# A change to a kernel

A Trainium2 kernel in raw Bass. Each change is traced through the code before it is run; then its result is given, and at the end why.

## The inputs

From the reference program:

~~~python
kernel_name = 'mk_early_fusion_d1_tok_img768_r4_c4f79b'
~~~

The reference program's inputs, by name, type and shape:

~~~text
x: float32 [4, 3, 96, 96]
txt: float32 [4, 512, 192]
L0_tok_curve: int32 [256, 2]
L0_tok_proj_w: float32 [192, 3]
L0_tok_proj_b: float32 [192]
L0_attn_Wq: float32 [192, 768]
L0_attn_Wk: float32 [192, 768]
L0_attn_Wv: float32 [192, 384]
L0_attn_Wg: float32 [192, 384]
L0_attn_Wo: float32 [384, 192]
L0_attn_gn_weight: float32 [384]
L0_attn_gn_bias: float32 [384]
L0_ffn_P: float32 [8, 192, 16]
L0_ffn_C: float32 [8, 64, 16]
L0_ffn_W1: float32 [8, 64, 16, 32]
L0_ffn_b1: float32 [8, 64, 32]
L0_ffn_W2: float32 [8, 64, 32, 16]
L0_ffn_b2: float32 [8, 64, 16]
L0_ffn_G1: float32 [128, 64]
L0_ffn_g1b: float32 [64]
L0_ffn_G2: float32 [64, 192]
L0_ffn_g2b: float32 [192]
~~~

## The kernel

This version passes the check below. Parts that the changes do not touch are left out, as marked.

~~~python
from contextlib import ExitStack
import concourse.bass as bass
from concourse import mybir
F32 = mybir.dt.float32
BF16 = mybir.dt.bfloat16
I32 = mybir.dt.int32
ALU = mybir.AluOpType
ACT = mybir.ActivationFunctionType
AXX = mybir.AxisListType.X
P = 128
B, CIN, IMG = 4, 3, 96
NPATCH, TXT, D = 256, 512, 192
D2 = D - P
T = NPATCH + TXT
CH = T // P
TILES = B * CH
PAIRS = TILES // 2
H, DQK, DV = 6, 128, 64
# ... lines 19 to 21 left out
S, R, M, TOPK, HID, GH = 8, 16, 64, 4, 32, 64
BLK = 512
NBLK = B * T // BLK
NIT = NBLK * 4
LEAD = 5
LENT = 1
RING = 16
GROUPS = NIT * 8
JBANK, PBANK, TBANK, WBANK, YBANK = 2, 3, 4, 5, 7
TAKEN = -2.0 ** 100
# ... lines 32 to 35 left out
def fused_layer(nc, t):
# ... lines 37 to 41 left out
    w_rows = nc.dram_tensor("w_rows", (2, M, NBLK, 2, BLK), F32, kind="Internal").ap()
    with ExitStack() as ctx:
        def alloc(stack, name, shape, dt=F32):
            return stack.enter_context(nc.sbuf_tensor(name, shape, dt))
        def sb(name, shape, dt=F32):
            return alloc(ctx, name, shape, dt)
        def sem(name):
            return ctx.enter_context(nc.semaphore(name))
        h = sb("h", [P, TILES, D])
        ident = sb("ident", [P, P])
        act_carrier = sb("act_carrier", [P, 1])
        halves = sb("halves", [P, P])
        stats = sb("stats", [P, TILES, 6])
        mean = sb("mean", [P, TILES])
        rstd = sb("rstd", [P, TILES])
        shift = sb("shift", [P, TILES])
        gns = sb("gns", [P, TILES, VP, 6])
        lns = sb("lns", [P, 4, TILES])
        zT = sb("zT", [P, B * T])
        cblk = sb("cblk", [P, S * M])
        pw = sb("pw", [P, 2, P])
        wo = sb("wo", [P, VP, D])
        gnw = sb("gnw", [P, VP])
        gnb = sb("gnb", [P, VP])
        gmv = sb("gmv", [P, B, VP, 2])
        gm = sb("gm", [P, 2, VP, 2])
        gtmp = sb("gtmp", [P, 6, 2, VP])
        gscale = sb("gscale", [P, B, VP])
        gbias = sb("gbias", [P, B, VP])
# ... lines 71 to 77 stand in the diff
            gate_a = alloc(region, "gate_a", [P, HALF, VP, P])
        with ExitStack() as region:
            x2 = alloc(region, "x2", [P, 4, D])
            sc = alloc(region, "sc", [P, S, M + 4])
            mr = alloc(region, "mr", [P, S, M + 4])
            wr = alloc(region, "wr", [P, 2, P])
            g2 = alloc(region, "g2", [GH + 1, D])
            zr = alloc(region, "zr", [P, BLK])
            zp = alloc(region, "zp", [P, 3, BLK], BF16)
            g1 = alloc(region, "g1", [P, 2, GH])
            g1b = alloc(region, "g1b", [GH, 8])
            alloc(region, "spare", [P, 888])
            x2T = alloc(region, "x2T", [P, 2, BLK])
            wT_even = alloc(region, "wT_even", [P, 4, BLK])
            dist = alloc(region, "dist", [P, S * M + S * TOPK])
            wn = alloc(region, "wn", [P, S, M])
            wp = alloc(region, "wp", [P, 3, 2, P], BF16)
            uT = x2T[0:GH + 1, 0, :]
        gap_a = ctx.enter_context(nc.sbuf_tensor("region_a", [P, 2 * HALF * VP * P], F32))
        with ExitStack() as region:
# ... lines 98 to 104 stand in the diff
            w1f = alloc(region, "w1f", [P, M * HID])
            w1p = alloc(region, "w1p", [P, 3, M * HID], BF16)
            b1f = alloc(region, "b1f", [P, P])
            b1p = alloc(region, "b1p", [P, 3, P], BF16)
# ... lines 109 to 135 left out
        with ExitStack() as region:
# ... lines 137 to 141 left out
            b2w = alloc(region, "b2w", [P, S, 32])
            sel = alloc(region, "sel", [P, 2, P], BF16)
            zq = (ring[:, 8:13, :].rearrange("p a n -> p (a n)").bitcast(BF16)[:, 0:9 * BLK]
# ... lines 145 to 147 left out
        ps = ctx.enter_context(nc.psum_tensor("ps", [P, 8 * 512], F32))
        def bank(n, a=0, b=512, p0=0, p1=P):
            return ps[p0:p1, n * 512 + a:n * 512 + b]
        block = ctx.enter_context(nc.Block())
        names = ("zeroed ld_img ld_text ld_row ld_col ld_wblk ld_q ld_k ld_vg ld_rope0 ld_rope1 ld_small ld_osc fill_set ld_mid ld_late ld_sel ld_w1 ld_scr0 ld_scr1 st_w1 st_z hot seen picked_s pix_t pixt_s img image "
                 "st1 st2 ln_var ln_std ln_done xn_d xn_t xn_e "
                 "q_full k_full v_full g_full rq rk aq ak v_out g_out turned kept sc m st_full st_out at_full o_out dchain "
                 "gn_in gn_m gn_dev gn_v gn_var gn_std gn_done yn yn_dve ones yg_e yg_o yg_t wo_s res "
                 "x2_d x2_t x2_e z_s z_e z_hi z_r z_mid z_lo b_hi b_r b_mid "
                 "w_stored r_stored zst_ld wst_ld spread0 spread1 spread2 spread3 w2_lo w2_hi s_full s_copied t_full wT_done "
                 "t_top t_mr p_dist e_done n_done p_em p_w hi_done r_done mid_done lo_done "
                 "duo_full duo_gelu duo_w duo_done two_full two_gelu two_done tri_full tri_gelu tri_done "
                 "second_done y_kept u_full u_done o_full "
                 "ready w1_lo fin_h stored").split()
        s = {n: sem(n) for n in names}
        lent = "t_mr p_dist p_w lo_done p_em n_done".split()
        def sums_before(k):
            return 2 * (k - k // CH)
        def attention_over(eng):
            eng.wait_ge(s["o_out"], TILES)
            eng.wait_ge(s["g_out"], TILES)
            eng.wait_ge(s["st_out"], sums_before(PAIRS))
        def gates_of(tile):
            blk, col = divmod(tile, 4)
# ... lines 172 to 177 stand in the diff
        def gated(a, b):
            half = a // HALF
            return (gate_a, gate_b)[half][:, a - half * HALF:b - half * HALF, :, :]
        def place(g):
# ... lines 182 to 195 left out
        def _(sp):
# ... lines 197 to 228 left out
            sp.dma_start(w_parts[:, :, :, :, :, 3, :].rearrange("a j t r m n -> (a j t r m) n").bitcast(F32),
                         t["zeros"].to_broadcast([S * M // 2, B * T // 2])).then_inc(s["zeroed"], 16)
# ... lines 231 to 234 left out
            def store_z(blk):
                sp.wait_ge(s["z_lo"], blk + 1)
                sp.dma_start(z_parts[:, :, blk * BLK:blk * BLK + BLK].rearrange("k p n -> p k n"),
                             z_parts_of(blk)).then_inc(s["st_z"], 16)
            def store_rows(tile):
                sp.wait_ge(s["wT_done"], tile + 1)
                blk, col = divmod(tile, 4)
                for jj in range(2):
                    sp.dma_start(w_rows[:, :, blk, jj, col * P:col * P + P].rearrange("a m n -> m a n"),
                                 gates_of(tile)[M * jj:M * jj + M, 1:4:2, :]).then_inc(s["r_stored"], 16)
            def store_gates(tile):
# ... lines 246 to 252 stand in the diff
                    sp.wait_ge(s["two_full"], 16 * (m - 1))
                if a == 0:
                    sp.wait_ge(s["st_z"], 16 * blk + 16)
                for n, k in enumerate((0, 0, 1, 0, 2, 1)):
                    sp.dma_start(zst[R * n:R * n + R, m % 2, :, :],
                                 z_parts[k, a * (4 * R):a * (4 * R) + 4 * R, blk * BLK:blk * BLK + BLK]
                                 .rearrange("(j r) n -> r j n", r=R)).then_inc(s["zst_ld"], 16)
            def load_gates(i):
                _, _, blk, a, kt = place(8 * i)
                sp.wait_ge(s["w_stored"], 48 * min(TILES, 4 * blk + 4))
                if i >= 2:
                    sp.wait_ge(s["duo_w"], 8 * (i - 1))
                v = [w_parts[a, j, kt, :, :, :, blk * BLK:blk * BLK + BLK].rearrange("r m k n -> (r m k) n") for j in range(2)]
# ... lines 266 to 273 left out
            def spread(g):
# ... lines 275 to 280 left out
                sp.dma_start(wbc[:, g % 4, :, :].rearrange("p j n -> p (j n)"),
                             w_rows[a, m:m + 4, blk, :, :].rearrange("m j n -> m (j n)")
                             .rearrange("(o m) n -> o m n", o=1).to_broadcast([HID, 4, 2 * BLK])).then_inc(s[f"spread{g % 4}"], 16)
# ... lines 284 to 296 left out
            sp.wait_ge(s["aq"], TILES)
            sp.wait_ge(s["ak"], TILES)
# ... lines 299 to 308 left out
            store_rows(3)
            store_gates(3)
# ... lines 311 to 320 left out
            store_rows(4)
            store_gates(4)
            for g in range(GROUPS):
                i, n = divmod(g, 8)
                tile = i + LEAD
# ... lines 326 to 334 left out
                    load_z(i // 2 + 1)
                if n == 5 and i % 4 == 1 and i > 1:
                    store_out(i // 4 - 1)
                if n == 6 and i in (1, 2, 3):
# ... lines 339 to 348 stand in the diff
        def _(pe):
            def keep_warm(n, to):
                for _ in range(n):
                    pe.matmul(bank(to), vn[:, 0, 0:2, :].rearrange("p e v -> p (e v)"),
# ... lines 353 to 357 left out
            for n in range(2):
                for k in range(3):
                    mm = pe.matmul(bank(3 * n + k, 0, 384), row_hot[:, n * P:n * P + P],
                                   xim[:, 384 * k:384 * k + 384], start=True, stop=True)
                mm.then_inc(s["seen"], 1)
# ... lines 363 to 378 left out
            def xn_turn(k):
                pe.wait_ge(s["xn_d"], k + 1)
                for n in range(3):
                    mm = pe.transpose(bank(7, n * P, n * P + P), xn[:, n, :], ident[:, :])
                mm.then_inc(s["xn_t"], 1)
# ... lines 384 to 388 left out
            def rest(to, step, k, col, n):
                for a in range(0, n, 512):
                    w = min(512, n - a)
                    for x in range(2):
                        mm = pe.matmul(bank(to + step * x + a // 512, 0, w), xnT[D2 * x:D2 * x + D2, k % 2, 2, :],
# ... lines 394 to 414 left out
            def gates(k):
# ... lines 416 to 421 left out
                for g in range(VP):
                    col = 2 * QK + HV + g * P
                    for x in range(2):
                        mm = pe.matmul(bank(2 + x, g * P, g * P + P), wcat[D2 * x:D2 * x + D2, 1, col:col + P],
                                       xnT[D2 * x:D2 * x + D2, k % 2, 2, :], start=False, stop=True,
                                       skip_group_check=True)
                mm.then_inc(s["g_full"], 1)
            def turn(k, x):
# ... lines 430 to 436 left out
                for kind in range(2):
                    for e in range(H):
                        col = 4 * 512 + (kind * H + e) * P
                        mm = pe.transpose(ps[:, col:col + P], t1[:, 2 * x + kind, e, :], ident[:, :])
                mm.then_inc(s["turned"], 1)
            def heads(k, x):
                pe.wait_ge(s["kept"], 2 * k + 2)
                for e in range(H):
                    col = 4 * 512 + (x * H + e) * P
                    mm = pe.matmul(ps[:, col:col + P], qkT[:, x, H + e, :], qkT[:, x, e, :], start=True, stop=True)
                mm.then_inc(s["sc"], 1)
            def sums(k, x):
                pe.wait_ge(s["v_out"], 2 * k + 2)
                pe.wait_ge(s["m"], 2 * k + 2)
                for e in range(H):
                    o = bank(4 + x, 384 + e * DV, 448 + e * DV) if e < 2 else bank(6, x * 256 + (e - 2) * DV, x * 256 + (e - 1) * DV)
                    mm = pe.matmul(o, t1[:, 2 * x + 1, e, :], vn[:, x, e, :], start=True, stop=True)
                mm.then_inc(s["st_full"], 1)
            def outputs(k, x):
# ... lines 456 to 458 left out
                for g in range(VP):
                    for part in range(2 if k % CH else 1):
                        for e in range(2):
                            o = bank(4 + x, g * P, g * P + P, e * DV, e * DV + DV)
                            if part == 0:
                                mm = pe.matmul(o, vn[:, x, 2 * g + e, :], pT[:, x, 2 * g + e, :], start=True,
                                               stop=(k % CH == 0))
                            else:
                                mm = pe.matmul(o, state[:, k % 2, x, 2 * g + e, :], qkT[:, x, 2 * g + e, :],
                                               start=False, stop=True)
                mm.then_inc(s["at_full"], 1)
# ... lines 470 to 478 left out
            def wo_pair(k, to):
# ... lines 480 to 486 left out
                for x in range(2):
                    for g in range(VP):
                        mm = pe.matmul(bank(to, x * D, x * D + D), v[:, x, g, :], wo[:, g, :], start=(g == 0),
                                       stop=(g == VP - 1))
                mm.then_inc(s["wo_s"], 1)
            def turn_x2(k, to):
                pe.wait_ge(s["x2_d"], k + 1)
                for x in range(2):
                    n = 2 * (k % 2) + x
                    pe.transpose(bank(to, x * P, x * P + P), x2[:, n, 0:P], ident[:, :])
                    mm = pe.transpose(bank(to, 256 + x * P, 256 + x * P + P, 0, D2), x2[:, n, P:D], ident[:, :])
                mm.then_inc(s["x2_t"], 1)
            def project_z(blk, to):
                pe.wait_ge(s["x2_e"], 2 * blk + 2)
                pe.matmul(bank(to), pw[:, 0, :], x2T[:, 0, :], start=True, stop=False)
                pe.matmul(bank(to), pw[0:D2, 1, :], x2T[0:D2, 1, :], start=False, stop=True).then_inc(s["z_s"], 1)
            def scores(tile, to):
                mm = pe.matmul(bank(to), zT[:, tile * P:tile * P + P], cblk[:, :], start=True, stop=True)
                mm.then_inc(s["s_full"], 1)
            def turn_gates(tile, to):
                pe.wait_ge(s["p_w"], LENT + tile + 1)
                for g in range(4):
                    mm = pe.transpose(bank(to, g * P, g * P + P),
                                      wn[:, 2 * g:2 * g + 2, :].rearrange("p s m -> p (s m)"), ident[:, :])
                mm.then_inc(s["t_full"], 1)
# ... lines 512 to 514 left out
            for k in range(PAIRS):
# ... lines 516 to 534 left out
                if k == 11:
                    pe.wait_ge(s["wT_done"], 2)
# ... lines 537 to 551 left out
                if k == 10:
                    pe.wait_ge(s["s_copied"], 2)
                    wo_pair(3, 7)
                if k == 11:
                    pe.wait_ge(s["s_copied"], 3)
# ... lines 557 to 573 left out
                if k + 1 < PAIRS:
# ... lines 575 to 578 left out
                    if k == 9:
                        pe.wait_ge(s["s_copied"], 1)
                    if k == 10:
                        pe.wait_ge(s["wT_done"], 1)
# ... lines 583 to 591 left out
            pe.wait_ge(s["v_out"], TILES)
# ... lines 593 to 605 left out
            pe.wait_ge(s["g_out"], TILES)
# ... lines 607 to 615 left out
            pe.wait_ge(s["wT_done"], 3)
            turn_gates(3, 1)
            pe.wait_ge(s["z_e"], 2)
            pe.wait_ge(s["s_copied"], 4)
# ... lines 620 to 634 left out
            pe.wait_ge(s["s_copied"], 5)
            pe.wait_ge(s["wT_done"], 4)
# ... lines 637 to 640 left out
            def first(g, j):
                i, n, blk, a, kt = place(g)
                to = (0, 1, JBANK, TBANK)[j]
# ... lines 644 to 665 left out
            def duo_gates(g):
# ... lines 667 to 673 left out
                for j in range(2):
                    q = 32 * ((n // 2 + j) % 4)
                    mm = pe.matmul(bank(WBANK + j), sel[q:q + 32, n % 2, :], wst[q:q + 32, i % 2, j, :],
                                   start=True, stop=True)
                mm.then_inc(s["duo_w"], 1)
            def second(g):
                i, n, blk, a, kt = place(g)
                if n == 0:
                    pe.wait_ge(s["w2_lo"], 16 * (i + 1))
                if n == 4:
                    pe.wait_ge(s["w2_hi"], 16 * (i + 1))
                if n == 0 and kt == 0:
                    pe.wait_ge(s["wT_done"], max(LEAD, 4 * blk + 4))
                    if g > 0:
                        pe.wait_ge(s["y_kept"], g // 16)
                    rows = wT_odd if blk % 2 else wT_even
                    for j in range(4):
                        pe.matmul(bank(YBANK, 0, 512, 32 * j, 32 * j + 32), b2w[:, 4 * a + j, :],
                                  rows[:, 2 * a + j // 2, :], start=True, stop=False, skip_group_check=True)
                pe.wait_ge(s["duo_done"], g + 1)
                pe.wait_ge(s["two_done"], g + 1)
                pe.wait_ge(s["tri_done"], g + 1)
                for j in range(4):
                    mm = pe.matmul(bank(YBANK, 0, 512, 32 * j, 32 * j + 32), w2cur[:, n, j, :],
                                   ring[:, (4 * g + j) % RING, :],
                                   start=False, stop=(n == 7 and kt == 1), skip_group_check=True)
                mm.then_inc(s["second_done"], 1)
# ... lines 701 to 707 stand in the diff
                pe.wait_ge(s["u_done"], blk + 1)
                if 2 * blk + half > 0:
                    pe.wait_ge(s["fin_h"], 2 * blk + half)
                for n in range(2):
                    col = (2 * half + n) * P
                    mm = pe.matmul(bank(to, n * D, n * D + D), uT[:, col:col + P], g2[:, :], start=True, stop=True)
                mm.then_inc(s["o_full"], 1)
            scores(LEAD, PBANK)
            duo_firsts(0)
            duo_gates(0)
            tri_first(0)
            two_first(0)
            for g in range(GROUPS):
# ... lines 721 to 728 stand in the diff
                        turn_x2(2 * i + 5, PBANK)
                    if n == 2:
                        project_z(i + 2, PBANK)
# ... lines 732 to 749 stand in the diff
                        first_final(i // 4 - 1, PBANK)
                    if n == 2:
                        second_final(i // 4 - 1, 0, PBANK)
                    if n == 3:
                        second_final(i // 4 - 1, 1, PBANK)
                if g + 1 < GROUPS:
                    duo_gates(g + 1)
# ... lines 757 to 762 stand in the diff
            pe.wait_ge(s["duo_done"], GROUPS)
            second_final(NBLK - 1, 0, WBANK)
            second_final(NBLK - 1, 1, WBANK + 1)
        @block.scalar
        def _(act):
            act.wait_ge(s["fill_set"], 1)
            act.activation(act_carrier[:, :], act_carrier[:, :], ACT.Sqrt)
            def pix_out(n):
                act.wait_ge(s["pix_t"], n + 1)
                act.copy(pixT[:, n, :], bank(6 + n, 0, P, 0, B * CIN + 1)).then_inc(s["pixt_s"], 1)
            def image_out(m, n, k):
                act.wait_ge(s["img"], m)
                act.copy(h[:, 12 * k + 2 * n:12 * k + 2 * n + 2, :],
# ... lines 776 to 785 left out
            def xn_out(k):
# ... lines 787 to 789 left out
                act.copy(xnT[:, k % 2, :, :], bank(7, 0, 3 * P).rearrange("p (x n) -> p x n", x=3)).then_inc(s["xn_e"], 1)
            def keep(k, x):
# ... lines 792 to 794 left out
                act.copy(qkT[:, x, :, :].rearrange("p h n -> p (h n)"), ps[:, 4 * 512:4 * 512 + 2 * QK]).then_inc(s["kept"], 1)
# ... lines 796 to 798 left out
            def normed(bb, half):
                act.wait_ge(s["gn_done"], bb + 1)
                for x in range(2):
                    b = 2 * bb + x
                    first = 12 * bb + 6 * half + x
                    for g in range(VP):
                        v = outs(first, first + 5, 2)[:, :, g, :]
                        mm = act.activation(v, v, ACT.Identity, bias=gbias[:, b, g:g + 1], scale=gscale[:, b, g:g + 1])
                mm.then_inc(s["yn"], 1)
            def x2_make(k, n):
# ... lines 809 to 811 left out
                for x in range(2):
                    tile = 2 * k + x
                    mm = act.activation(x2[:, 2 * (k % 2) + x, :], h[:, tile, :], ACT.Identity,
                                        bias=shift[:, tile:tile + 1], scale=rstd[:, tile:tile + 1])
                mm.then_inc(s["x2_d"], 1)
            def x2_out(k, at):
# ... lines 818 to 821 left out
                act.copy(x2T[:, 0, col:col + 2 * P], bank(at, 0, 2 * P))
                act.copy(x2T[0:D2, 1, col:col + 2 * P], bank(at, 2 * P, 4 * P, 0, D2)).then_inc(s["x2_e"], 1)
            def z_out(blk, at):
                act.wait_ge(s["z_s"], blk + 1)
                act.copy(zT[:, blk * BLK:blk * BLK + BLK], bank(at)).then_inc(s["z_e"], 1)
            def z_high(blk):
                act.wait_ge(s["z_e"], blk + 1)
                if 0 < blk < NBLK:
                    act.wait_ge(s["st_z"], 16 * blk)
                act.copy(z_parts_of(blk)[:, 0, :], zT[:, blk * BLK:blk * BLK + BLK]).then_inc(s["z_hi"], 1)
            def z_mid(blk):
                act.wait_ge(s["z_r"], blk + 1)
                act.copy(z_parts_of(blk)[:, 1, :], zr[:, :]).then_inc(s["z_mid"], 1)
            def copy_scores(tile, at):
                act.wait_ge(s["s_full"], tile + 1)
# ... lines 837 to 842 stand in the diff
            def keep_gates(tile, at):
                act.wait_ge(s["t_full"], tile + 1)
                if tile >= 8:
                    act.wait_ge(s["r_stored"], 32 * (tile - 7))
                    act.wait_ge(s["lo_done"], LENT + tile - 7)
                act.copy(gates_of(tile), bank(at).rearrange("p (g n) -> p g n", g=4)).then_inc(s["wT_done"], 1)
            ln_root(1, 0, 4)
            xn_out(0)
            ln_root(2, 4, TILES)
            act.activation(act_carrier[:, :], ident[:, 0:1], ACT.Silu)
            for k in range(PAIRS):
# ... lines 854 to 859 left out
                if k == 11:
                    keep_gates(1, 7)
                if p >= 0:
                    keep(p, 1)
                if k == 1:
                    act.wait_ge(s["ld_w1"], 32)
                    act.copy(w1p[:, 0, :], w1f[:, :])
                    act.copy(b1p[:, 0, :], b1f[:, :]).then_inc(s["b_hi"], 1)
                if k == 3:
                    act.wait_ge(s["b_r"], 1)
                    act.copy(w1p[:, 1, :], w1f[:, :])
                    act.copy(b1p[:, 1, :], b1f[:, :]).then_inc(s["b_mid"], 1)
# ... lines 872 to 905 left out
            keep_gates(2, 1)
            exps(3)
# ... lines 908 to 917 left out
            keep_gates(3, 1)
# ... lines 919 to 923 left out
            exps(4)
            act.activation(act_carrier[:, :], ident[:, 0:1], ACT.Gelu_apprx_tanh)
            z_out(2, 7)
            z_high(2)
            z_mid(2)
# ... lines 929 to 935 stand in the diff
                if blk > 0:
                    act.wait_ge(s["o_full"], 2 * blk)
                act.activation(uT[0:GH, :], bank(at, 0, 512, 0, GH), ACT.Gelu_apprx_tanh,
                               bias=g1b[:, 0:1]).then_inc(s["u_done"], 1)
            copy_scores(LEAD, PBANK)
            for g in range(GROUPS):
                i, n = divmod(g, 8)
                slot = (4 * g) % RING
                tile = i + LEAD
# ... lines 945 to 952 stand in the diff
                act.activation(ring[:, slot + 3, :], bank(TBANK), ACT.Gelu_apprx_tanh).then_inc(s["tri_gelu"], 1)
                act.wait_ge(s["two_full"], g + 1)
                act.activation(bank(JBANK), bank(JBANK), ACT.Gelu_apprx_tanh).then_inc(s["two_gelu"], 1)
                if i in (1, 2, 3):
                    if n == 0:
                        x2_out(2 * i + 4, PBANK)
                    if n == 1:
                        x2_out(2 * i + 5, PBANK)
                    if n == 2:
                        z_out(i + 2, PBANK)
                        z_high(i + 2)
                    if n == 4:
# ... lines 965 to 972 stand in the diff
                    copy_scores(tile + 1, PBANK)
            keep_y(2 * NBLK - 1)
            final_gelu(NBLK - 1, PBANK)
        @block.vector
        def _(dve):
            links = [0]
            def link(ins):
                links[0] += 1
                ins.then_inc(s["dchain"], 1)
# ... lines 982 to 987 left out
            for n in range(2):
                ins = dve.tensor_scalar(col_hot[:, n, :], iota_x[:, :], curve_f[:, n, 0:1], None, ALU.is_equal)
            link(ins)
            for n in range(2):
                dve.wait_ge(s["seen"], n + 1)
                link(dve.tensor_tensor(picked.rearrange("p (k b x) -> p k b x", k=3, x=IMG),
                                       ps[:, 3 * n * 512:(3 * n + 3) * 512].rearrange("p (k f) -> p k f", k=3)[:, :, 0:384]
                                       .rearrange("p k (b x) -> p k b x", x=IMG),
                                       _mid2(col_hot[:, n, :], 3, 4), ALU.mult))
                dve.tensor_reduce(pix[:, n, 0:B * CIN], picked.rearrange("p (n x) -> p n x", x=IMG), AXX,
# ... lines 998 to 1007 left out
            def variances(a, b):
# ... lines 1009 to 1016 left out
                dve.scalar_tensor_tensor(l2, l0, 0.25, l1, ALU.mult, ALU.add).then_inc(s["ln_var"], 1)
# ... lines 1018 to 1020 left out
            def shifts(n, a, b):
                inverses(n, a, b)
                dve.scalar_tensor_tensor(shift[:, a:b], mean[:, a:b], -1.0, rstd[:, a:b], ALU.mult,
                                         ALU.mult).then_inc(s["ln_done"], 1)
# ... lines 1025 to 1027 left out
            def xn_make(k):
                if k > 0:
                    dve.wait_ge(s["xn_t"], k)
                for x in range(2):
# ... lines 1032 to 1034 left out
                    ins = dve.tensor_scalar(xn[:, 2, D2 * x:D2 * x + D2], h[:, n, P:D], mean[:, n:n + 1],
                                            rstd[:, n:n + 1], ALU.subtract, ALU.mult)
                ins.then_inc(s["xn_d"], 1)
# ... lines 1038 to 1041 left out
            dve.wait_ge(s["st1"], TILES)
# ... lines 1043 to 1045 left out
            def rotate(k, x, kind):
# ... lines 1047 to 1061 left out
                dve.tensor_tensor(t2[:, n, :, hd:], src[:, :, 0:hd], _mid(rope[:, c, 2 * kind + 1, hd:], H),
                                  ALU.mult).then_inc(s["r" + what], 1)
            def values(k, x):
# ... lines 1065 to 1070 left out
                dve.tensor_tensor(vn[:, x, :, :], bank(x, 0, HV).rearrange("p (h v) -> p h v", v=DV),
                                  _last(vscale[:, k % CH, :], DV), ALU.mult).then_inc(s["v_out"], 1)
# ... lines 1073 to 1086 left out
            def mask(k, x):
                dve.wait_ge(s["sc"], 2 * k + 2)
# ... lines 1089 to 1091 left out
                dve.tensor_tensor(pT[:, x, :, :], ps[:, col:col + QK].rearrange("p (h n) -> p h n", n=P),
                                  _mid(causal[:, :], H), ALU.mult).then_inc(s["m"], 1)
            def outputs(k, x):
# ... lines 1095 to 1097 left out
                dve.tensor_tensor(outs(2 * k + x, 2 * k + x + 1).rearrange("p o g n -> p (o g n)"), bank(4 + x, 0, HV),
                                  oscale[:, k % CH, :, :].rearrange("p g n -> p (g n)"), ALU.mult).then_inc(s["o_out"], 1)
            def group_stats(k):
                dve.wait_ge(s["o_out"], 2 * k + 2)
                for x in range(2):
                    for g in range(VP):
                        ins = dve.bn_stats(gns[:, 2 * k + x, g, :], outs(2 * k + x, 2 * k + x + 1)[:, 0, g, :])
                ins.then_inc(s["st1"], 1)
            def gn_aggr(bb):
                dve.wait_ge(s["st1"], TILES + 6 * bb + 6)
                for x in range(2):
                    first = 12 * bb + x
                    for g in range(VP):
                        ins = dve.bn_aggr(gmv[:, 2 * bb + x, g, :], gns[:, first:first + 11:2, g, :])
                ins.then_inc(s["gn_in"], 1)
            def gn_dev(bb, at):
# ... lines 1114 to 1117 left out
                dve.tensor_tensor(gtmp[:, 1, :, :], gtmp[:, 0, :, :], gtmp[:, 0, :, :], ALU.mult).then_inc(s["gn_dev"], 1)
# ... lines 1119 to 1123 left out
            def gn_scale(bb):
# ... lines 1125 to 1130 left out
                dve.tensor_tensor(bi, _mid(gnb[:, :], 2), gtmp[:, 5, :, :], ALU.subtract).then_inc(s["gn_done"], 1)
            def gate_mul(k):
# ... lines 1133 to 1137 left out
                ins = dve.tensor_tensor(v, v, gated(2 * k, 2 * k + 2).rearrange("p a g n -> p (a g n)"), ALU.mult)
                if k < PAIRS // 2:
                    ins.then_inc(s["yg_e"], 1)
                else:
                    ins.then_inc(s["yg_t"], 1)
            def normed(half):
                bb = 1
                dve.wait_ge(s["gn_done"], bb + 1)
                for x in range(2):
                    b = 2 * bb + x
                    first = 12 * bb + x
                    for g in range(VP):
                        v = outs(first, first + 5, 2)[:, :, g, :]
                        ins = dve.tensor_scalar(v, v, gscale[:, b, g:g + 1], gbias[:, b, g:g + 1], ALU.mult, ALU.add)
                ins.then_inc(s["yn_dve"], 1)
# ... lines 1153 to 1160 left out
            def z_rest(blk):
# ... lines 1162 to 1164 left out
                dve.tensor_tensor(zr[:, :], zT[:, blk * BLK:blk * BLK + BLK], z_parts_of(blk)[:, 0, :],
                                  ALU.subtract).then_inc(s["z_r"], 1)
            def z_low(blk):
                dve.wait_ge(s["z_mid"], blk + 1)
                dve.tensor_tensor(z_parts_of(blk)[:, 2, :], zr[:, :], z_parts_of(blk)[:, 1, :],
                                  ALU.subtract).then_inc(s["z_lo"], 1)
            def carry_waits():
                dve.memset(carrier[:, :], 0.0)
            def largest(tile, g0, g1):
                if g0 == 0:
                    dve.wait_ge(s["s_copied"], tile + 1)
                    dve.wait_ge(s["p_dist"], LENT + tile)
                    carry_waits()
                for g in range(g0, g1):
                    ins = dve.max(top8[:, g, :], sc[:, g, 0:M])
                if g1 < S:
                    return
                ins.then_inc(s["t_top"], 1)
                dve.wait_ge(s["t_top"], tile * 3 + 1)
                dve.tensor_copy(top4[:, :, :], top8[:, :, 0:TOPK]).then_inc(s["t_top"], 1)
                dve.wait_ge(s["t_top"], tile * 3 + 2)
                dve.memset(top8[:, :, TOPK:8], FILLER).then_inc(s["t_top"], 1)
# ... lines 1187 to 1210 stand in the diff
                last = p >= 0
                if k + 1 < PAIRS:
                    xn_make(k + 1)
                if k == 9:
                    shifts(3, 0, 4)
                if k == 10:
                    residual(2, 7)
                    mark(0, 0, S)
# ... lines 1219 to 1231 left out
                if k == 10:
                    chosen_exps(0)
                    normaliser(0)
                    largest(1, 0, S)
                if k == 11:
                    largest(2, 0, S)
# ... lines 1238 to 1327 left out
            for g in range(GROUPS):
                i, n = divmod(g, 8)
                slot = (4 * g) % RING
                tile = i + LEAD
# ... lines 1332 to 1334 left out
                dve.tensor_tensor(v, ps[:, WBANK * 512:WBANK * 512 + 1024], v, ALU.mult).then_inc(s["duo_done"], 1)
                dve.wait_ge(s["two_gelu"], g + 1)
                dve.wait_ge(s[f"spread{g % 4}"], 16 * (g // 4 + 1))
                dve.tensor_tensor(ring[:, slot + 2, :], bank(JBANK), wbc[:, g % 4, 0, :],
                                  ALU.mult).then_inc(s["two_done"], 1)
# ... lines 1340 to 1343 left out
                if i == 4 and n == 0:
                    dve.wait_ge(s["z_s"], NBLK)
                    dve.memset(uT, 1.0).then_inc(s["ones"], 1)
                if i % 4 == 1 and i > 1 and n in (2, 3):
                    finish(i // 4 - 1, n - 2, PBANK)
# ... lines 1349 to 1353 left out
                if g == 4:
                    shifts(5, 12, 24)
                if n in (0, 1) and tile < TILES:
                    if i == 0 and n == 0:
# ... lines 1358 to 1364 stand in the diff
                    largest(tile + 1, 4 * (n - 5), 4 * (n - 4))
                if n == 7 and tile + 1 < TILES:
                    mark(tile + 1, 0, 3)
            finish(NBLK - 1, 0, WBANK)
            finish(NBLK - 1, 1, WBANK + 1)
        @block.gpsimd
        def _(pool):
            pool.memset(act_carrier[:, :], 1.0)
            pool.memset(vn[:, :, :, :], 0.0).then_inc(s["fill_set"], 1)
            for n in lent:
                pool.nop().then_inc(s[n], LENT)
            def rest_of_w1(c):
                a = c * BLK
                pool.tensor_tensor(w1f[:, a:a + BLK], w1f[:, a:a + BLK], w1p[:, 0, a:a + BLK], ALU.subtract)
            def low_of_w1(c):
                a = c * BLK
                pool.tensor_tensor(w1p[:, 2, a:a + BLK], w1f[:, a:a + BLK], w1p[:, 1, a:a + BLK], ALU.subtract)
# ... lines 1382 to 1389 left out
            def gate_mul(k):
                pool.wait_ge(s["yn"], min(3, k // 3 + 1))
                v = outs(2 * k, 2 * k + 2).rearrange("p a g n -> p (a g n)")
                pool.tensor_tensor(v, v, gated(2 * k, 2 * k + 2).rearrange("p a g n -> p (a g n)"),
                                   ALU.mult).then_inc(s["yg_o"], 1)
            def z_rest(blk):
                pool.wait_ge(s["z_hi"], blk + 1)
                if blk > 0:
                    pool.wait_ge(s["z_lo"], blk)
                pool.tensor_tensor(zr[:, :], zT[:, blk * BLK:blk * BLK + BLK], zp[:, 0, :], ALU.subtract).then_inc(s["z_r"], 1)
            def z_low(blk):
# ... lines 1401 to 1432 stand in the diff
                for x in range(2):
                    tile = 2 * k + x
                    ins = pool.tensor_scalar(x2[:, 2 * (k % 2) + x, :], h[:, tile, :], mean[:, tile:tile + 1],
                                             rstd[:, tile:tile + 1], ALU.subtract, ALU.mult)
                ins.then_inc(s["x2_d"], 1)
            for k in range(PAIRS):
# ... lines 1439 to 1458 left out
                if k == 10:
                    weights(0)
# ... lines 1461 to 1471 left out
                if k == 2:
                    rest_of_w1(3)
                    pool.tensor_tensor(b1f[:, :], b1f[:, :], b1p[:, 0, :], ALU.subtract).then_inc(s["b_r"], 1)
                if k == 4:
                    low_of_w1(3)
                    pool.tensor_tensor(b1p[:, 2, :], b1f[:, :], b1p[:, 1, :], ALU.subtract).then_inc(s["w1_lo"], 1)
                if k == 9:
                    gate_mul(5)
                if k == 10:
                    weights(1)
                    high_part(0)
                    low_parts(0)
                if k == 11:
                    z_low(0)
            weights(2)
            distances(3)
            high_part(2)
            low_parts(2)
            weights(3)
            high_part(3)
            low_parts(3)
# ... lines 1493 to 1495 left out
            weights(4)
            z_rest(2)
            z_low(2)
            high_part(4)
            low_parts(4)
            for g in range(GROUPS):
                i, n = divmod(g, 8)
                tile = i + LEAD
                slot = (4 * g + 3) % RING
                pool.wait_ge(s["tri_gelu"], g + 1)
                pool.wait_ge(s[f"spread{g % 4}"], 16 * (g // 4 + 1))
                pool.tensor_tensor(ring[:, slot, :], ring[:, slot, :], wbc[:, g % 4, 1, :], ALU.mult).then_inc(s["tri_done"], 1)
                if n == 0 and i == 0:
# ... lines 1509 to 1520 stand in the diff
    return v.rearrange("p (o d) -> p o d", o=1).to_broadcast([v.shape[0], n, v.shape[1]])
def _mid2(v, n, m):
    return v.rearrange("p (o q d) -> p o q d", o=1, q=1).to_broadcast([v.shape[0], n, m, v.shape[1]])
def _last(v, n):
    return v.rearrange("p (d o) -> p d o", o=1).to_broadcast([v.shape[0], v.shape[1], n])
# ... lines 1526 to 1555 left out
def layouts(i):
# ... lines 1557 to 1581 left out
    g1 = np.zeros((4, 32, 2, GH), f)
# ... lines 1583 to 1607 left out
~~~

## The check

Each version is built for the chip and then run in the instruction-level simulator with its race detector on. The run must end, and the outputs must be finite and agree with the reference within bounds. A version can fail by a data race, a semaphore race, a deadlock, NaN or inf, wrong values, a read of memory that it has not written, or a refusal by the build. The simulator fills memory that was never written with NaN and refuses most reads of bytes that still belong to an earlier tile.

## Change 1, to the kernel above

~~~diff
--- before.py
+++ after.py
@@ -71,7 +71,7 @@
         carrier = sb("carrier", [P, 1])
         top8 = sb("top8", [P, S, 8])
         top4 = sb("top4", [P, S, TOPK])
-        norm = sb("norm", [P, 2, S])
+        norm = sb("norm", [P, 2, 2, S])
         HALF = TILES // 2
         with ExitStack() as region:
             oT_a = alloc(region, "oT_a", [P, HALF, VP, P])
@@ -98,7 +98,10 @@
             oT_b = alloc(region, "oT_b", [P, HALF, VP, P])
             gate_b = alloc(region, "gate_b", [P, HALF, VP, P])
         with ExitStack() as region:
-            ysum = alloc(region, "ysum", [P, 2 * NBLK, BLK])
+            ysum = alloc(region, "ysum", [P, 4, BLK])
+            dist2 = alloc(region, "dist2", [P, 2, S * M + S * TOPK])
+            mr2 = alloc(region, "mr2", [P, 2, S, M + 4])
+            wp2 = alloc(region, "wp2", [P, 2, 3, 2, P], BF16)
             zst = alloc(region, "zst", [P, 2, 4, BLK], BF16)
             wst = alloc(region, "wst", [P, 2, 2, BLK], BF16)
         with ExitStack() as region:
@@ -172,6 +175,14 @@
             return (wT_odd if blk % 2 else wT_even)[:, :, col * P:col * P + P]
         def z_parts_of(blk):
             return zp[:, :, :]
+        def dist_of(tile):
+            return dist2[:, tile % 2, :] if tile >= LEAD else dist[:, :]
+        def mr_of(tile):
+            return mr2[:, tile % 2, :, :] if tile >= LEAD else mr[:, :, :]
+        def wp_of(tile):
+            return wp2[:, tile % 2, :, :, :] if tile >= LEAD else wp[:, :, :, :]
+        def before(tile):
+            return tile - 1 if tile > LEAD else tile
         def outs(a, b, step=1):
             half = a // HALF
             return (oT_a, oT_b)[half][:, a - half * HALF:b - half * HALF:step, :, :]
@@ -246,7 +257,7 @@
                 sp.wait_ge(s["lo_done"], LENT + tile + 1)
                 for k in range(3):
                     sp.dma_start(w_parts[:, :, :, :, :, k, tile * P:tile * P + P].rearrange("g j t r m n -> (j t r m) g n"),
-                                 wp[:, k, :, :]).then_inc(s["w_stored"], 16)
+                                 wp_of(tile)[:, k, :, :]).then_inc(s["w_stored"], 16)
             def load_z(m):
                 blk, a = divmod(m, 2)
                 if m >= 2:
@@ -339,10 +350,19 @@
                     store_z(i + 2)
                 if n == 6 and i + 1 < NIT:
                     load_w2(i + 1, 0)
-                if n == 7 and tile < TILES:
-                    store_rows(tile)
-                if n == 0 and LEAD < tile <= TILES:
-                    store_gates(tile - 1)
+                if i == 0 and n == 7:
+                    store_rows(LEAD)
+                if i == 1 and n == 0:
+                    store_gates(LEAD)
+                if i % 2 == 0 and 0 < i and n == 7 and tile < TILES:
+                    store_rows(tile - 1)
+                if i % 2 == 1 and 1 < i and tile <= TILES:
+                    if n == 0:
+                        store_gates(tile - 2)
+                    if n == 1:
+                        store_rows(tile - 1)
+                    if n == 2:
+                        store_gates(tile - 1)
             store_out(NBLK - 1)
             sp.wait_ge(s["stored"], 16 * 2 * NBLK)
         @block.tensor
@@ -701,7 +721,7 @@
             def first_final(blk, to):
                 pe.wait_ge(s["y_kept"], 2 * blk + 2)
                 for a in range(2):
-                    mm = pe.matmul(bank(to, 0, 512, 0, GH), g1[:, a, :], ysum[:, 2 * blk + a, :],
+                    mm = pe.matmul(bank(to, 0, 512, 0, GH), g1[:, a, :], ysum[:, (2 * blk + a) % 4, :],
                                    start=(a == 0), stop=(a == 1))
                 mm.then_inc(s["u_full"], 1)
             def second_final(blk, half, to):
@@ -721,8 +741,8 @@
                 i, n = divmod(g, 8)
                 tile = i + LEAD
                 if i in (1, 2, 3):
-                    if n == 0:
-                        pe.wait_ge(s["wT_done"], tile)
+                    if n == 0 and i < 3:
+                        pe.wait_ge(s["wT_done"], LEAD + 1 if i == 2 else tile)
                         turn_x2(2 * i + 4, PBANK)
                     if n == 1:
                         pe.wait_ge(s["x2_e"], 2 * i + 5)
@@ -732,18 +752,29 @@
                     if n == 4:
                         pe.wait_ge(s["z_e"], i + 3)
                 if n == 4 and tile + 1 < TILES:
-                    pe.wait_ge(s["wT_done"], tile)
+                    pe.wait_ge(s["wT_done"], tile if i % 2 else max(LEAD, tile - 1))
                     if i > 4:
                         pe.wait_ge(s["fin_h"], 2 * ((i - 1) // 4))
                     scores(tile + 1, PBANK)
                 if g + 1 < GROUPS:
                     duo_firsts(g + 1)
                     tri_first(g + 1)
-                if g >= 2 and g % 16 != 2:
+                filled = i % 2 == 0 and tile < TILES
+                if g >= 2 and g % 16 != 2 and not (filled and n in (4, 5)):
                     second(g - 2)
-                if n == 5 and tile < TILES:
-                    pe.wait_ge(s["s_copied"], min(TILES, tile + 2))
+                if i == 3 and n == 0:
+                    pe.wait_ge(s["wT_done"], tile)
+                    turn_x2(2 * i + 4, PBANK)
+                if i == 0 and n == 5:
+                    pe.wait_ge(s["s_copied"], tile + 2)
                     turn_gates(tile, PBANK)
+                if i % 2 == 0 and 0 < i and tile < TILES:
+                    if n == 5:
+                        pe.wait_ge(s["s_copied"], min(TILES, tile + 2))
+                        turn_gates(tile - 1, PBANK)
+                    if n == 7:
+                        pe.wait_ge(s["wT_done"], tile)
+                        turn_gates(tile, PBANK)
                 if i % 4 == 1 and i > 1:
                     if n == 0:
                         pe.wait_ge(s["wT_done"], min(TILES, tile))
@@ -757,6 +788,9 @@
                     two_first(g + 1)
                 if g % 16 == 2:
                     second(g - 2)
+                if filled and n == 3:
+                    second(g - 1)
+                    second(g)
             second(GROUPS - 2)
             second(GROUPS - 1)
             first_final(NBLK - 1, PBANK)
@@ -837,6 +871,12 @@
                 act.wait_ge(s["t_mr"], LENT + tile)
                 act.wait_ge(s["p_dist"], LENT + tile)
                 act.copy(sc[:, :, 0:M], bank(at).rearrange("p (s m) -> p s m", m=M)).then_inc(s["s_copied"], 1)
+            def pair_exps(tile):
+                act.wait_ge(s["p_dist"], LENT + tile + 1)
+                if tile == LEAD:
+                    act.activation(dist_of(tile), dist_of(tile), ACT.Exp).then_inc(s["e_done"], 1)
+                else:
+                    act.activation(dist2[:, :, :], dist2[:, :, :], ACT.Exp).then_inc(s["e_done"], 2)
             def exps(tile):
                 act.wait_ge(s["p_dist"], LENT + tile + 1)
                 act.activation(dist[:, :], dist[:, :], ACT.Exp).then_inc(s["e_done"], 1)
@@ -929,7 +969,9 @@
             keep_gates(4, 7)
             def keep_y(m):
                 act.wait_ge(s["second_done"], 16 * m + 16)
-                act.copy(ysum[:, m, :], bank(YBANK)).then_inc(s["y_kept"], 1)
+                if m >= 4:
+                    act.wait_ge(s["u_full"], m // 2 - 1)
+                act.copy(ysum[:, m % 4, :], bank(YBANK)).then_inc(s["y_kept"], 1)
             def final_gelu(blk, at):
                 act.wait_ge(s["ones"], 1)
                 act.wait_ge(s["u_full"], blk + 1)
@@ -945,8 +987,12 @@
                 act.wait_ge(s["duo_full"], g + 1)
                 act.activation(ring[:, slot:slot + 2, :].rearrange("p a n -> p (a n)"), ps[:, 0:2 * BLK],
                                ACT.Gelu_apprx_tanh).then_inc(s["duo_gelu"], 1)
-                if n == 6 and tile < TILES:
+                if i == 0 and n == 6:
                     keep_gates(tile, PBANK)
+                if i % 2 == 0 and 0 < i and n == 6 and tile < TILES:
+                    keep_gates(tile - 1, PBANK)
+                if i % 2 == 1 and 1 < i and n == 0 and tile <= TILES:
+                    keep_gates(tile - 1, PBANK)
                 if g >= 18 and g % 16 == 2:
                     keep_y(g // 16 - 1)
                 act.wait_ge(s["tri_full"], g + 1)
@@ -965,8 +1011,8 @@
                         z_mid(i + 2)
                 if n == 1 and i % 4 == 1 and i > 1:
                     final_gelu(i // 4 - 1, PBANK)
-                if n == 3 and tile < TILES:
-                    exps(tile)
+                if i % 2 == 0 and n == 3 and tile < TILES:
+                    pair_exps(tile)
                 if g == 3:
                     ln_root(5, 12, 24)
                 if n == 4 and tile + 1 < TILES:
@@ -1187,24 +1233,24 @@
             def mark(tile, g0, g1):
                 if g0 == 0:
                     dve.wait_ge(s["t_top"], tile * 3 + 3)
-                    dve.wait_ge(s["p_w"], LENT + tile)
+                    dve.wait_ge(s["p_w"], LENT + before(tile))
                     carry_waits()
                 for g in range(g0, g1):
-                    ins = dve.match_replace(mr[:, g, :], top8[:, g, :], sc[:, g, :], TAKEN)
+                    ins = dve.match_replace(mr_of(tile)[:, g, :], top8[:, g, :], sc[:, g, :], TAKEN)
                 if g1 == S:
                     ins.then_inc(s["t_mr"], 1)
             def normaliser(tile):
                 dve.wait_ge(s["e_done"], tile + 1)
-                dve.wait_ge(s["p_w"], LENT + tile)
-                dve.tensor_reduce(norm[:, 0, :], dist[:, S * M:].rearrange("p (s k) -> p s k", k=TOPK), AXX,
+                dve.wait_ge(s["p_w"], LENT + before(tile))
+                dve.tensor_reduce(norm[:, tile % 2, 0, :], dist_of(tile)[:, S * M:].rearrange("p (s k) -> p s k", k=TOPK), AXX,
                                   ALU.add).then_inc(s["n_done"], 1)
                 dve.wait_ge(s["n_done"], LENT + tile * 2 + 1)
-                dve.reciprocal(norm[:, 1, :], norm[:, 0, :]).then_inc(s["n_done"], 1)
+                dve.reciprocal(norm[:, tile % 2, 1, :], norm[:, tile % 2, 0, :]).then_inc(s["n_done"], 1)
             def chosen_exps(tile):
                 dve.wait_ge(s["t_mr"], LENT + tile + 1)
                 dve.wait_ge(s["e_done"], tile + 1)
-                dve.scalar_tensor_tensor(mr[:, :, 0:M], mr[:, :, 0:M], TAKEN,
-                                         dist[:, 0:S * M].rearrange("p (s m) -> p s m", m=M),
+                dve.scalar_tensor_tensor(mr_of(tile)[:, :, 0:M], mr_of(tile)[:, :, 0:M], TAKEN,
+                                         dist_of(tile)[:, 0:S * M].rearrange("p (s m) -> p s m", m=M),
                                          ALU.is_equal, ALU.mult).then_inc(s["p_em"], 1)
             for k in range(PAIRS):
                 p = k - 1
@@ -1358,7 +1404,10 @@
                         largest(tile, 0, S)
                         mark(tile, 0, 3)
                     mark(tile, 3 * n + 3, min(S, 3 * n + 6))
-                if n == 3 and tile < TILES:
+                if i % 2 == 0 and n == 3 and tile < TILES:
+                    if i > 0:
+                        chosen_exps(tile - 1)
+                        normaliser(tile - 1)
                     chosen_exps(tile)
                     normaliser(tile)
                 if n in (5, 6) and tile + 1 < TILES:
@@ -1401,32 +1450,32 @@
                 pool.wait_ge(s["z_mid"], blk + 1)
                 pool.tensor_tensor(zp[:, 2, :], zr[:, :], zp[:, 1, :], ALU.subtract).then_inc(s["z_lo"], 1)
             def distances(tile):
-                pool.wait_ge(s["p_em"], LENT + tile)
-                pool.wait_ge(s["n_done"], LENT + tile * 2)
+                pool.wait_ge(s["p_em"], LENT + before(tile))
+                pool.wait_ge(s["n_done"], LENT + before(tile) * 2)
                 pool.wait_ge(s["t_top"], tile * 3 + 3)
                 pool.wait_ge(s["s_copied"], tile + 1)
-                pool.tensor_tensor(dist[:, 0:S * M].rearrange("p (s m) -> p s m", m=M), sc[:, :, 0:M],
+                pool.tensor_tensor(dist_of(tile)[:, 0:S * M].rearrange("p (s m) -> p s m", m=M), sc[:, :, 0:M],
                                    _last(top4[:, :, 0], M), ALU.subtract)
-                pool.tensor_tensor(dist[:, S * M:].rearrange("p (s k) -> p s k", k=TOPK), top4[:, :, :],
+                pool.tensor_tensor(dist_of(tile)[:, S * M:].rearrange("p (s k) -> p s k", k=TOPK), top4[:, :, :],
                                    _last(top4[:, :, 0], TOPK), ALU.subtract).then_inc(s["p_dist"], 1)
             def weights(tile):
                 pool.wait_ge(s["p_em"], LENT + tile + 1)
                 pool.wait_ge(s["n_done"], LENT + tile * 2 + 2)
                 if tile > 0:
                     pool.wait_ge(s["t_full"], tile)
-                pool.tensor_tensor(wn[:, :, :], mr[:, :, 0:M], _last(norm[:, 1, :], M), ALU.mult).then_inc(s["p_w"], 1)
+                pool.tensor_tensor(wn[:, :, :], mr_of(tile)[:, :, 0:M], _last(norm[:, tile % 2, 1, :], M), ALU.mult).then_inc(s["p_w"], 1)
             def high_part(tile):
                 pool.wait_ge(s["wT_done"], tile + 1)
                 if tile > 0:
-                    pool.wait_ge(s["w_stored"], 48 * tile)
-                pool.tensor_copy(wp[:, 0, :, :], gates_of(tile)[:, 0:4:2, :]).then_inc(s["hi_done"], 1)
+                    pool.wait_ge(s["w_stored"], 48 * before(tile))
+                pool.tensor_copy(wp_of(tile)[:, 0, :, :], gates_of(tile)[:, 0:4:2, :]).then_inc(s["hi_done"], 1)
                 pool.wait_ge(s["hi_done"], tile + 1)
-                pool.tensor_tensor(wr[:, :, :], gates_of(tile)[:, 0:4:2, :], wp[:, 0, :, :], ALU.subtract).then_inc(s["r_done"], 1)
+                pool.tensor_tensor(wr[:, :, :], gates_of(tile)[:, 0:4:2, :], wp_of(tile)[:, 0, :, :], ALU.subtract).then_inc(s["r_done"], 1)
             def low_parts(tile):
                 pool.wait_ge(s["r_done"], tile + 1)
-                pool.tensor_copy(wp[:, 1, :, :], wr[:, :, :]).then_inc(s["mid_done"], 1)
+                pool.tensor_copy(wp_of(tile)[:, 1, :, :], wr[:, :, :]).then_inc(s["mid_done"], 1)
                 pool.wait_ge(s["mid_done"], tile + 1)
-                pool.tensor_tensor(wp[:, 2, :, :], wr[:, :, :], wp[:, 1, :, :], ALU.subtract).then_inc(s["lo_done"], 1)
+                pool.tensor_tensor(wp_of(tile)[:, 2, :, :], wr[:, :, :], wp_of(tile)[:, 1, :, :], ALU.subtract).then_inc(s["lo_done"], 1)
             def x2_make(k):
                 pool.wait_ge(s["ln_done"], 3)
                 pool.wait_ge(s["x2_t"], k - 1)
@@ -1509,12 +1558,26 @@
                     distances(tile)
                 if i < 3 and n in (5, 6):
                     x2_make(2 * i + 1 + n)
-                if n == 3 and tile < TILES:
-                    weights(tile)
-                if n == 6 and tile < TILES:
-                    high_part(tile)
-                if n == 7 and tile < TILES:
-                    low_parts(tile)
+                if i == 0:
+                    if n == 3:
+                        weights(tile)
+                    if n == 6:
+                        high_part(tile)
+                    if n == 7:
+                        low_parts(tile)
+                if i % 2 == 0 and 0 < i and tile < TILES:
+                    if n == 3:
+                        weights(tile - 1)
+                    if n == 6:
+                        weights(tile)
+                        high_part(tile - 1)
+                    if n == 7:
+                        low_parts(tile - 1)
+                if i % 2 == 1 and 1 < i and tile <= TILES:
+                    if n == 0:
+                        high_part(tile - 1)
+                    if n == 1:
+                        low_parts(tile - 1)
                 if n == 7 and tile + 1 < TILES:
                     distances(tile + 1)
 def _mid(v, n):
~~~

### Trace

1. Hunks in order.
- `norm` becomes `[P, 2, 2, S]`.
- The overlay region's `ysum` shrinks from 12 to 4 slots. `dist2`, `mr2` and `wp2` (two slots each) are added, and `zst`/`wst` shift.
- Helpers `dist_of`, `mr_of`, `wp_of` and `before` are added.
- `store_gates` reads `wp_of(tile)`; SP regroups `store_rows`/`store_gates` (`r_stored`, `w_stored`).
- `first_final` indexes `ysum` mod 4.
- PE: `turn_x2`, `scores`, `second` and `turn_gates` are retimed (PBANK, YBANK).
- ACT: `pair_exps`, `keep_y` with a `u_full` wait, and retimed `keep_gates`.
- DVE: `mark`, `normaliser` and `chosen_exps` use two slots.
- Pool: `distances`, `weights`, `high_part` and `low_parts` use two slots and are retimed.

2. Space and operands. Old `ysum` is 12*2048 = 24576 B. The new set is 8192 + 4352 + 4352 + 3072 = 19968 B, so the region shrinks. All new operands are SBUF tiles under the same instructions, and the Pool ones never touch PSUM. `mr2` is written over all M + 4 columns by `match_replace` before `chosen_exps` reads it.

3. Does `dist2` hit live `oT_b` bytes? It sits at 8192..12544 of the region, inside `oT_b` (18432 B). Its first writer, `distances(5)`, waits `s_copied` 6, which follows PE's `scores(LEAD, PBANK)`, issued after the pre-loop PE work. `zst` now starts at 19968, inside `gate_b`; the wait before the first `load_z` is in omitted lines and is not judged.

4. `ysum` mod 4. `keep_y(4)` reuses slot 0 and waits `u_full` 4//2-1 = 1, the reader `first_final(0)` at i=5 (g=40); `keep_y(4)` runs at g=82. `keep_y(10)` waits 4: `first_final(3)`, at i=17, before g=178. The last, m=11, also waits 4. Slots are safe and no cycle forms.

5. Exponent path. `e_done` is 6 after tile 5; `pair_exps(7)` waits `p_dist` LENT+8 and adds 2, giving 8. `chosen_exps(6)` needs 7 and `chosen_exps(7)` needs 8: met. `distances(7)` rewrites slot 1 after `p_em` LENT+6 and `n_done` LENT+12, so tile 5's readers are done. `distances(8)` waits LENT+7, tile 6's reader. `mark(8)` waits `p_w` LENT+7, that is `weights(6)`. `normaliser(7)` waits LENT+6, after `weights(5)` read norm slot 1. Apart from the opening `LENT` that Pool adds, each is raised by one engine: Pool, DVE or, for `e_done`, ACT. The two-slot logic holds here.

6. `wn` and PBANK for the pair. At i=2: PE n=5 `turn_gates(6)`; ACT n=6 `keep_gates(6)`; Pool n=6 `weights(7)` after `t_full` 7; PE n=7 waits `wT_done` 7 and `p_w` LENT+8, then `turn_gates(7)`; ACT i=3 n=0 `keep_gates(7)`; PE i=3 n=0 waits `wT_done` 8 before `turn_x2(10)`. No circle.

7. Is `turn_x2(8)` at i=2 safe with the weaker wait `LEAD + 1`? PBANK last held `scores(7)` (g=12), read by `copy_scores(7)` at ACT g=12. The odd-i `s_copied` wait left with the old `turn_gates`. However, PE at g=15 ran `second(13)`, waiting `two_done` 14; DVE made that after `two_gelu` 14, which ACT issued after `copy_scores(7)`. ACT is strict FIFO by the Trainium skill's PSUM page, so `two_done` closes this.

8. The `filled` reordering. At n=3 (g=19): `second(17)`, then at the end `second(18)` and `second(19)`; g=20 and 21 skip, g=22 does `second(20)`. Each group appears once. `second(19)` needs products whose inputs PE issued in g=18, so nothing waits on PE's future.

9. SP order. `load_gates(4)` waits `w_stored` 48*8, and `store_gates(7)` now comes at i=3 n=2 rather than n=0. Which n calls `load_gates(i + 1)` is left out, so a cycle there can neither be shown nor excluded.

10. `wp2` and `w_stored`. The old wait was `48 * tile`: every store issued so far, since `store_gates(tile)` itself comes after `high_part(tile)`. The new wait is `48 * before(tile)`. Tile 6: 48*5 = 240, already met on Pool by `high_part(5)` (`before(5)` = 5). Tile 7: 48*6 = 288, meant to say that tile 5's three DMAs have finished reading `wp2` slot 1.

11. Who can raise `w_stored` at that wait? Tile 5's 48 were issued by SP at i=1 n=0. Tile 6's `store_gates(6)` is issued at SP i=3 n=0 after `lo_done` LENT+7, which Pool gives at i=2 n=7, just before `high_part(7)` at Pool i=3 n=0. Does anything make SP or Pool see 288 before `store_gates(6)` goes out? `high_part(6)` asked only 240; the printed `load_gates` wait for blk 0 asks 192 and for blk 1 asks 384, and 384 cannot be met until tile 7 is stored. `store_gates` itself waits only `lo_done` in the printed lines. Nothing printed does.

12. So six DMAs on one semaphore may be in flight, and 288 can be reached from 240 by a mixture of tile 5's and tile 6's increments. The Trainium skill's DMA page says completion is not FIFO per issuing engine, and that with two DMAs in flight on one semaphore a wait can pass before the earlier one has landed. Being issued much earlier gives no order. If it passes early, Pool's `tensor_copy(wp_of(7)[:, 0...])` overwrites slot 1 while a store of tile 5 may still read it.

13. Does it recur? `high_part(8)` (336) and `high_part(9)` (384) are covered by `load_gates(4)`'s 384 through PE and ACT. `high_part(10)` at i=6 waits 48*9 = 432 with tiles 8 (SP i=5 n=0) and 9 (i=5 n=2) both out: the same ambiguity.

14. Compare `r_stored`: `keep_gates(8)` waits 32, an old tile. Whether the `spread` loads already imply it rests on omitted lines, but that wait is unchanged. The four `spread` semaphores do keep concurrent loads apart, whereas `w_stored` is now shared by stores in flight together.

15. Weighing. The arithmetic of slots, banks and groups is consistent; values would probably agree in an ordinary run. The fault met first is the `w_stored` wait at `high_part(7)`: increments of two unordered DMA sets can meet it. The overwrite of `wp2` is its consequence, ranked behind as a data race; a deadlock in SP's hidden order is only possible. The forecast is a semaphore race.

Verdict before the run: it fails with a semaphore race (chance of passing: 24 in 100).

### Result

The version passed the check. It also gave the right result on a Trainium2 chip.

## Why change 1 passed

A near version deadlocked:

~~~text
DeadlockException: Deadlock detected!
simulate(): machine quiescent with 5 timeline(s) still parked — deadlock:
  Core 0: PE waits for ACT, ACT waits for PE.
  Core 0: PE is stuck at I-3459 (EventSemaphore, just before kernel.py:516): wT_done (Sem196) is 6 and must be >= 7. ACT I-7365 (TensorCopy, kernel.py:888) would add 1, but comes 33 instructions after I-7310, where ACT is stuck; 17 more instructions would add to it.
  Core 0: ACT is stuck at I-7310 (EventSemaphore, just before kernel.py:856): x2_t (Sem172) is 8 and must be >= 9. PE I-3463 (Matmult, kernel.py:517) would add 1, but comes 4 instructions after I-3459, where PE is stuck; 3 more instructions would add to it.
[cut]
~~~

From that version to this one:

~~~diff
--- before.py
+++ after.py
@@ -743,5 +743,5 @@
                 if i in (1, 2, 3):
                     if n == 0 and i < 3:
-                        pe.wait_ge(s["wT_done"], tile)
+                        pe.wait_ge(s["wT_done"], LEAD + 1 if i == 2 else tile)
                         turn_x2(2 * i + 4, PBANK)
                     if n == 1:
~~~

The place most easily broken is PE's first `turn_x2` at i=2, n=0 (g=16). Tile 6's transpose now waits until n=5 and its `keep_gates(tile - 1, PBANK)` on ACT until n=6 (g=22). A PE wait for `wT_done` 7 at g=16 would therefore need a copy that ACT makes only after g=16's own `x2_out(8)`, which waits for that PE transpose.

The near version had exactly that wait, `pe.wait_ge(s["wT_done"], tile)` with tile 7. Its message shows `wT_done` at 6 of 7 on PE and `x2_t` at 8 of 9 on ACT. I-7365, which would add the seventh, comes after I-7310, where ACT is stuck.

`LEAD + 1 if i == 2 else tile` asks 6, met by `keep_gates(5)` at ACT g=6. PBANK stays safe: its last use before g=16, tile 7's scores, was read at ACT g=12. PE's `second(13)` at g=15 waits `two_done` 14, and hence `two_gelu` 14, which ACT issues after that copy. At i=3 the wait for 8 can be met because ACT makes `keep_gates(7)` at n=0 ahead of that group's `x2_out(10)`, and PE issued `turn_gates(7)` at i=2, n=7; the move of `turn_x2` after `second` is not what makes it legal.

The deciding rule, that an in-order engine cannot reach an instruction behind its own stuck wait, comes from the code and the message.

The trace in hindsight. Step 12 went wrong. It treated `w_stored` as the only order between tile 5's stores and `high_part(7)`. Pool first passes `pool.wait_ge(s[f"spread{g % 4}"], 16 * (g // 4 + 1))` for g=24. Reuse of the four `wbc` slots should put that DMA after group 20, so behind tile 5's stores, issued by SP at g=8; the waits inside `spread` and its calls are in omitted lines, so this is inferred. Step 11's "Nothing printed does" fails the same way: Pool passes the spread wait for g=23 before `low_parts(6)` lets `store_gates(6)` go out.

The DMA page says each engine's increment is a strongly ordered write, landing after all its earlier writes. The printed access patterns (128 partitions for the stores, HID = 32 outermost for the spread's source) likely give k = 16, so a full spread count covers tile 5's increments on every engine. The page's "not FIFO" example is a later k = 1 DMA. Step 13's 432 at `high_part(10)` closes alike, with the spread for g=54. Whether the race detector reasons this way is not shown; the passing version has no reported race.

Step 7 asked only whether the weaker wait was safe for PBANK, not why `tile` would have deadlocked; step 6 found no circle without visiting that wait.

To carry over. When a producer is moved later in a software-pipelined loop, recheck each wait whose threshold counted it against the engines' program order. Before calling a shared DMA semaphore ambiguous, look for a later-issued DMA, on the same queue and on all the same engines, whose full completion the waiter has already passed.
